# A change to a kernel

A Trainium2 kernel in Tile. Each change is traced through the code before it is run; then its result is given, and at the end why.

## The inputs

From the reference program:

~~~python
kernel_name = 'mk_adj_preln_d2_adj_128_2a0b0d'
def setup_inputs(seed: int = 0):
    np.random.seed(seed)
    _w = jnp.asarray
    def _rec_inputs():
        import jax
        import jax.numpy as jnp
        _gk = jax.random.key(seed)
        x = -0.000929 + 1 * jax.random.normal(jax.random.fold_in(_gk, 1), (3327, 128), jnp.float32)
        _w = (1.0 + jnp.arange(3327, dtype=jnp.float32)) ** -0.5
        _w = _w / _w.mean()
        _pij = jnp.clip(0.00240457 * _w[:, None] * _w[None, :], 0.0, 1.0)
        _a = jax.random.uniform(jax.random.fold_in(_gk, 2), (3327, 3327)) < _pij
        _af = _a.astype(jnp.float32)
        adj = _af
        return x, adj
    x, adj = _rec_inputs()
    def _L0_gnn_setup():
        import jax, jax.numpy as jnp
        import numpy as np
        N, C_IN, C_OUT = (8192, 128, 128)
        BN_EPS = 1e-05
        EDGE_PROB = 0.004
        key = jax.random.key(seed)
        k1, k2, k3, k4, k5, k6 = jax.random.split(key, 6)
        node_features = jax.random.normal(k1, (N, C_IN), dtype=jnp.float32)
        adjacency_matrix = (jax.random.uniform(k2, (N, N)) < EDGE_PROB).astype(jnp.float32)
        s = 1.0 / np.sqrt(C_IN)
        W_n = jax.random.uniform(k3, (C_OUT, C_IN), jnp.float32, -s, s)
        b_n = jax.random.uniform(k4, (C_OUT,), jnp.float32, -s, s)
        W_c = jax.random.uniform(k5, (C_OUT, C_IN), jnp.float32, -s, s)
        b_c = jax.random.uniform(k6, (C_OUT,), jnp.float32, -s, s)
        gamma = jnp.ones((C_OUT,), jnp.float32)
        beta = jnp.zeros((C_OUT,), jnp.float32)
        return {'node_features': node_features, 'adjacency_matrix': adjacency_matrix, 'W_n': W_n, 'b_n': b_n, 'W_c': W_c, 'b_c': b_c, 'gamma': gamma, 'beta': beta}
    _L0_gnn_all = _L0_gnn_setup()
    _L0_gnn_in = {k: v for k, v in _L0_gnn_all.items() if k in ('W_n', 'b_n', 'W_c', 'b_c', 'gamma', 'beta', )}
    del _L0_gnn_all
    def _L1_gnn_setup():
        import jax, jax.numpy as jnp
        import numpy as np
        N = 1024
        D = 128
        H = 8
        key = jax.random.key(seed)
        ks = jax.random.split(key, 7)
        s = (D * H) ** (-0.5)
        return {'x': jax.random.normal(ks[0], (N, D), dtype=jnp.float32), 'spatial_encoding': jax.random.normal(ks[1], (N, N), dtype=jnp.float32), 'edge_encoding': jax.random.normal(ks[2], (N, N), dtype=jnp.float32), 'Wq': jax.random.normal(ks[3], (D * H, D), dtype=jnp.float32) * s, 'Wk': jax.random.normal(ks[4], (D * H, D), dtype=jnp.float32) * s, 'Wv': jax.random.normal(ks[5], (D * H, D), dtype=jnp.float32) * s, 'Wo': jax.random.normal(ks[6], (D, D * H), dtype=jnp.float32) * s}
    _L1_gnn_all = _L1_gnn_setup()
    _L1_gnn_in = {k: v for k, v in _L1_gnn_all.items() if k in ('Wq', 'Wk', 'Wv', 'Wo', )}
    del _L1_gnn_all
    return {
        "x": x,
        "adj": adj,
        "L0_gnn_W_n": _L0_gnn_in["W_n"],
        "L0_gnn_b_n": _L0_gnn_in["b_n"],
        "L0_gnn_W_c": _L0_gnn_in["W_c"],
        "L0_gnn_b_c": _L0_gnn_in["b_c"],
        "L0_gnn_gamma": _L0_gnn_in["gamma"],
        "L0_gnn_beta": _L0_gnn_in["beta"],
        "L1_gnn_Wq": _L1_gnn_in["Wq"],
        "L1_gnn_Wk": _L1_gnn_in["Wk"],
        "L1_gnn_Wv": _L1_gnn_in["Wv"],
        "L1_gnn_Wo": _L1_gnn_in["Wo"],
    }
~~~

## The kernel

This version passes the check below. Parts that the changes do not touch are left out, as marked.

~~~python
import math
from contextlib import ExitStack
import concourse.bass as bass
import concourse.tile as tile
from concourse import bass_isa, mybir
from concourse.masks import make_identity
from concourse._compat import with_exitstack
F32 = mybir.dt.float32
F32R = mybir.dt.float32r
I32 = mybir.dt.int32
AF = mybir.ActivationFunctionType
ALU = mybir.AluOpType
AX = mybir.AxisListType
PSUM = bass.MemoryType.PSUM
DRAM = bass.MemoryType.DRAM
N = 3327
D = 128
H = 8
P = 128
NC = 26
T = N * D
NP = NC * P
NB = 512
G = 4
EPS = 1e-5
HALF = 0.5 / math.sqrt(D)
SAFE = 30.0
SU = NC // 2
WC = 19
CH = 4 * NP // D
NG = D // G
EARLY = 3
def pieces(r):
    return [(p0, p1) for p0, p1 in ((0, r // 16 * 16), (r // 16 * 16, r)) if p1 > p0]
# ... lines 35 to 52 left out
):
# ... lines 54 to 58 left out
    blocks = [(n0, min(NB, N - n0)) for n0 in range(0, N, NB)]
    const = ctx.enter_context(tc.tile_pool(name="const", bufs=1))
    dram = ctx.enter_context(tc.tile_pool(name="dram", bufs=1, space=DRAM))
    TP = T + P
    qT = dram.tile([2 * H, TP], F32, name="qT")
    kT = dram.tile([2 * H, TP], F32, name="kT")
    sT = dram.tile([1, T + H], F32, name="sT")
    v1 = dram.tile([TP, H + 1], F32, name="v1")
    att = dram.tile([TP, H], F32, name="att")
    wd = dram.tile([NC - WC, P, N], F32, name="wd")
    xd = dram.tile([NP, D], F32, name="xd")
    hd = dram.tile([P, NP], F32, name="hd")
# ... lines 71 to 74 left out
    ident = const.tile([P, P], F32, name="ident")
    make_identity(nc, ident)
    ones = const.tile([P, P], F32, name="ones")
    nc.vector.memset(ones, 1.0)
    eps = const.tile([P, 1], F32, name="eps")
    nc.vector.memset(eps, EPS)
    wqk = [const.tile([P, H * D], F32, name=n) for n in ("wq", "wk", "wv")]
    wo = const.tile([P, H, D], F32, name="wo")
    amax = const.tile([P, NC], F32, name="amax")
    norm = const.tile([1, 4], F32, name="norm")
    flag = const.tile([1, 1], I32, name="flag")
    low = const.tile([P, 1], F32, name="low")
    LAG = 2
    PRE = 2
    FROM = 4
    qkp = ctx.enter_context(tc.tile_pool(name="qk", bufs=1))
    ksp = ctx.enter_context(tc.tile_pool(name="ks", bufs=1))
    def tile_set(x):
        q = qkp.tile([P, NP], F32R, name=f"q{x}")
        k = qkp.tile([P, NC, P], F32R, name=f"k{x}")
        v = qkp.tile([P, G, NC, H + 1], F32, name=f"v{x}")
        nc.vector.memset(v[96:, :, NC - 1, :], 0.0)
        return q, k, v
    sets = [tile_set(x) for x in range(2)]
    def q_loads(q, p0, d):
        qs = qT[:, bass.ds(d * N, NP)].rearrange("(a h) n -> a h n", h=H)
        return [(q[p0 + i * H : p0 + (i + 1) * H].bitcast(F32), qs[i // 2]) for i in range(4)]
    def k_loads(k, p0, d, n0, n):
        cols = bass.ds(d * N + n0, n)
        return [
            (k[p0 + i * 2 * H : p0 + (i + 1) * 2 * H].bitcast(F32), kT[:, cols])
            for i in range(2)
        ]
    def loads(tiles, d, alone=False):
        q, k, v = tiles
        W = NC * (H + 1)
        vd = v1b[bass.ds(d, G), :]
        vs = v.rearrange("p b c h -> p b (c h)")
        def dma(*args):
            return lambda: nc.sync.dma_start(*args)
        def batch(b):
            return d + b if b else d
        qs = [
            (lambda a=a: nc.scalar.dma_start(*a)) if alone else dma(*a)
            for b in range(G) for a in q_loads(q, 32 * b, batch(b))
        ]
        vv = [
            dma(vs[p0:p1], vd[:, p0 * W : p1 * W].rearrange("b (p w) -> p b w", w=W))
            for p0, p1 in ((0, 112), (112, P - 1))
        ]
        vv.append(dma(
            vs[P - 1 : P, :, : W - (H + 1)],
            vd[:, (P - 1) * W :].rearrange("b (o w) -> o b w", o=1),
        ))
        todo = []
        for half in range(2):
            if alone and half == 0:
                todo += [qs.pop(0) for _ in range(len(qs))]
            ks = ksp.tile([P, NP // 2], F32R, name="ks")
            for b in range(G):
                todo += [
                    dma(*a)
                    for a in k_loads(ks, 32 * b, batch(b), half * (NP // 2), NP // 2)
                ]
            todo += vv if half == 0 else []
            todo += [qs.pop(0) for _ in range(2) if qs]
            for c in range(0, NC, 4):
                n = min(4, NC - c)
                def sort(ks=ks, c=c, n=n, half=half):
                    (nc.vector if alone and c % 8 else nc.gpsimd).tensor_copy(
                        k[:, c : c + n, half * 64 : half * 64 + 64],
                        ks.bitcast(F32).rearrange("g (p c) -> g c p", c=NC)[:, c : c + n, :],
                    )
                todo.append(sort)
                if qs:
                    todo.append(qs.pop(0))
        assert not qs
        return todo
    def projection(wk, hj, j, s, e, quick, ov):
        bank = yield
        nc.tensor.matmul(
            bank[:CH], hj, wqk[s][:, e * NB : (e + 1) * NB], start=True, stop=True
        )
        yield
        tok = slice(j * CH * D, (j + 1) * CH * D)
        if s == 2:
            nc.vector.tensor_copy(
                ov[:CH, e * 64 : (e + 1) * 64, :H],
                bank[:CH].rearrange("p (u h) -> p u h", h=H),
            )
            yield
            if e:
                nc.sync.dma_start(
                    v1[tok, :].rearrange("(p u) h -> p u h", u=D), ov[:CH]
                )
            return
        o = wk.tile([P, 2, NB], F32R, name="o")
        if quick:
            nc.scalar.copy(o[:CH, 0], bank[:CH])
            nc.vector.tensor_sub(o[:CH, 1], bank[:CH], o[:CH, 0].bitcast(F32))
        else:
            f = wk.tile([P, NB], F32, name="pf")
            nc.vector.tensor_copy(f[:CH], bank[:CH])
            nc.gpsimd.tensor_copy(o[:CH, 0], f[:CH])
            nc.gpsimd.tensor_tensor(
                o[:CH, 1], f[:CH], o[:CH, 0].bitcast(F32), ALU.subtract
            )
        yield
        for a in range(2):
            g = a * H + e * (H // 2)
            nc.sync.dma_start(
                (qT, kT)[s][g : g + H // 2, tok].rearrange("g (p u) -> p g u", u=D),
                o[:CH, a].bitcast(F32).rearrange("p (h u) -> p h u", u=D),
            )
    def projections(wk, hj, j, quick, ov):
        return [projection(wk, hj, j, s, e, quick, ov) for s in range(3) for e in range(2)]
    def outputs(wk, j):
        r = min(CH, N - j * CH)
        t = wk.tile([P, H, D], F32, name="t4")
        nc.sync.dma_start(
            t[:CH].rearrange("p e j -> p (e j)"), atr[j * CH : (j + 1) * CH, :]
        )
        xj = wk.tile([P, D], F32, name="xj")
        nc.sync.dma_start(xj[:CH], xd[j * CH : (j + 1) * CH, :])
        tT = wk.tile([P, H, P], F32, name="t4")
        def turn(e):
            bank = yield
            pt = bank.rearrange("p (i q) -> p i q", i=4)
            for i in range(4):
                nc.tensor.transpose(pt[:, i, :CH], t[:CH, 4 * e + i, :], ident[:CH, :CH])
            yield
            nc.vector.tensor_copy(tT[:, 4 * e : 4 * e + 4, :CH], pt[:, :, :CH])
            yield
        def last():
            bank = yield
            for e in range(H):
                nc.tensor.matmul(
                    bank[:CH, :D], tT[:, e, :CH], wo[:, e, :], start=(e == 0), stop=(e == H - 1)
                )
            yield
            y = wk.tile([P, D], F32, name="y")
            nc.vector.tensor_add(y[:CH], bank[:CH, :D], xj[:CH])
            yield
            for p0, p1 in pieces(r):
                nc.sync.dma_start(out[j * CH + p0 : j * CH + p1, :], y[p0:p1])
        return [turn(0), turn(1), last()]
    def drive(part, bank=None):
        if bank is not None:
            next(part)
            part.send(bank)
        else:
            next(part, None)
    with tc.tile_pool(name="l0", bufs=1) as l0, tc.tile_pool(
        name="l0adj", bufs=3
    ) as ap, tc.tile_pool(name="l0s", bufs=2) as sp, tc.tile_pool(
        name="l0p", bufs=1, space=PSUM
    ) as pp:
        xs = l0.tile([P, NC, D], F32, name="xs")
        A = l0.tile([P, NC, D], F32, name="A")
        B = l0.tile([P, NC, P], F32, name="B")
        C = l0.tile([P, NC, P], F32, name="C")
        A2, B2, C2 = (t.rearrange("p c d -> p (c d)") for t in (A, B, C))
        junk = l0.tile([P, N], mybir.dt.bfloat16, name="junk")
        deg = l0.tile([P, NC], F32, name="deg")
        rdeg = l0.tile([P, NC], F32, name="rdeg")
        wn = l0.tile([P, D], F32, name="wn")
        wc = l0.tile([P, D], F32, name="wc")
        cols = l0.tile([P, 4], F32, name="cols")
        bias = l0.tile([P, 1], F32, name="bias")
        acc = [pp.tile([P, NB], F32, name=f"acc{i}") for i in range(len(blocks))]
        aside = pp.tile([P, NB], F32, name="aside")
# ... lines 246 to 249 left out
        for p0, p1 in pieces(N - (NC - 1) * P):
# ... lines 251 to 260 left out
        st = l0.tile([P, NC, 6], F32, name="ln_st")
        mv = l0.tile([P, NC, 2], F32, name="ln_mv")
        sd = l0.tile([P, NC], F32, name="ln_sd")
        rs = l0.tile([P, NC], F32, name="ln_rs")
        mr = l0.tile([P, NC], F32, name="ln_mr")
        def stats(i, root=True):
            cs = range(4 * i, min(NC, 4 * i + 4))
            for c in cs:
                nc.vector.bn_stats(st[:, c, :], xs[:, c, :])
            for c in cs:
                nc.vector.bn_aggr(mv[:, c, :], st[:, c, :])
            if root:
                roots(4 * i, min(NC, 4 * i + 4))
        def roots(c0, c1):
            nc.scalar.activation(sd[:, c0:c1], mv[:, c0:c1, 1], AF.Sqrt, bias=eps)
        def factors(c0, c1):
            nc.vector.reciprocal(rs[:, c0:c1], sd[:, c0:c1])
            nc.vector.scalar_tensor_tensor(
                mr[:, c0:c1], mv[:, c0:c1, 0], -1.0, rs[:, c0:c1], ALU.mult, ALU.mult
            )
        def normalise(i, dst):
            factors(4 * i, min(NC, 4 * i + 4))
            for c in range(4 * i, min(NC, 4 * i + 4)):
                nc.scalar.activation(
                    dst[:, c, :], xs[:, c, :], AF.Relu,
                    bias=mr[:, c : c + 1], scale=rs[:, c : c + 1],
                )
        def turned(i, src, bank):
            n = min(4, NC - 4 * i)
            pt = bank.rearrange("p (i q) -> p i q", i=4)
            for j in range(n):
                nc.tensor.transpose(pt[:, j, :], src[:, 4 * i + j, :], ident)
            return pt[:, :n, :], slice(4 * i, 4 * i + n)
        NQ = (NC + 3) // 4
# ... lines 295 to 300 left out
        def beside(x):
            if x < NQ:
                pt, cs = turned(x, A, aside)
                nc.scalar.copy(B[:, cs, :], pt)
            elif x < 2 * NQ:
                n0 = (x - NQ) * NB
                w = min(NB, NP - n0)
                nc.tensor.matmul(
                    aside[:, :w], wc, B2[:, n0 : n0 + w], start=True, stop=True
                )
                nc.scalar.activation(
                    C2[:, n0 : n0 + w], aside[:, :w], AF.Identity, bias=bias
                )
            elif x < 2 * NQ + 4:
                i = x - 2 * NQ
                sq = sp.tile([P, NB], F32, name="sq")
                w = wqk[i // 2][:, i % 2 * NB : (i % 2 + 1) * NB]
                nc.gpsimd.tensor_tensor(sq, w, w, ALU.mult)
                nc.tensor.matmul(aside[:1, :], ones[:, :1], sq, start=True, stop=True)
                nc.vector.tensor_reduce(norm[:, i : i + 1], aside[:1, :], AX.X, ALU.max)
        def spread(i):
            n = min(4, NC - 4 * i)
            cs = slice(4 * i, 4 * i + n)
            z = sp.tile([P, 4], F32, name="z")
            nc.vector.tensor_scalar(z[:, :n], deg[:, cs], 0.0, None, ALU.is_equal)
            nc.vector.tensor_add(deg[:, cs], deg[:, cs], z[:, :n])
            nc.vector.reciprocal(rdeg[:, cs], deg[:, cs])
            dg = sp.tile([P, 4, P], F32, name="dg")
            for j in range(n):
                nc.gpsimd.tensor_scalar(
                    dg[:, j, :], ident, rdeg[:, 4 * i + j : 4 * i + j + 1], None, ALU.mult
                )
            nc.tensor.matmul(
                aside[:, : n * P], ones, dg[:, :n, :].rearrange("p i q -> p (i q)"),
                start=True, stop=True,
            )
            nc.scalar.copy(B2[:, 4 * i * P : (4 * i + n) * P], aside[:, : n * P])
        for c in range(NC):
            a = ap.tile([P, 7 * NB], F32, name="a")
# ... lines 340 to 353 left out
            i = c - 2 * NQ - 5
            if 0 <= i < NQ - 2 and 4 * i + 4 <= c:
                spread(i)
        spread(NQ - 2)
        weights = []
        for y, (n0, w) in enumerate(blocks[:EARLY]):
            a = ap.tile([P, 7 * NB], F32, name="a")
# ... lines 361 to 363 left out
        def weigh_early():
            a7, n0, w = weights.pop(0)
            nc.scalar.activation(a7[:, :, :w], a7[:, :, :w], AF.Exp, bias=low, scale=2.0)
            nc.sync.dma_start(
                wd[:, :, n0 : n0 + w].rearrange("c p n -> p c n"), a7[:, :, :w]
            )
        top = l0.tile([P, 1], F32, name="top")
        nc.vector.tensor_reduce(top, amax, AX.X, ALU.max)
        nc.tensor.transpose(aside[:1, :P], top, ident)
        b = l0.tile([1, 6], F32, name="bound")
# ... lines 374 to 379 left out
        nc.vector.tensor_scalar(
            b[:, 0:1], b[:, 0:1], (1.001 * D * H * HALF) ** 2, None, ALU.mult
        )
        nc.vector.tensor_reduce(b[:, 1:2], aside[:1, :P], AX.X, ALU.max)
        nc.vector.tensor_scalar(b[:, 2:3], b[:, 1:2], -1.0, SAFE / 2, ALU.mult, ALU.add)
        nc.vector.tensor_tensor(b[:, 3:4], b[:, 2:3], b[:, 2:3], ALU.mult)
        nc.vector.tensor_tensor(b[:, 3:4], b[:, 0:1], b[:, 3:4], ALU.is_le)
        nc.vector.tensor_scalar(b[:, 2:3], b[:, 2:3], 0.0, None, ALU.is_ge)
        nc.vector.tensor_tensor(b[:, 2:3], b[:, 2:3], b[:, 3:4], ALU.mult)
        nc.vector.tensor_scalar(flag, b[:, 2:3], -1.0, 1.0, ALU.mult, ALU.add)
        for i in range(2):
            nc.vector.tensor_scalar(
                b[:, 4 + i : 5 + i], b[:, 2:3], 1e30, -1e30, ALU.mult, ALU.add
            )
        nc.tensor.matmul(aside[:, :2], ones[:1, :P], b[:, 4:6], start=True, stop=True)
        nc.vector.tensor_copy(low, aside[:, :1])
        spread(NQ - 1)
        bst = l0.tile([P, NQ, 6], F32, name="bn_st")
        bmv = l0.tile([P, 2], F32, name="bn_mv")
        scale = l0.tile([P, 1], F32, name="bn_scale")
        shift = l0.tile([P, 1], F32, name="bn_shift")
        nc.vector.memset(A2[:, N:NP], 0.0)
        def hidden(i):
            n0, w = blocks[i]
            s = slice(n0, n0 + w)
            nc.vector.tensor_tensor(A2[:, s], acc[i][:, :w], C2[:, s], ALU.add)
            nc.vector.bn_stats(bst[:, i, :], A2[:, s])
        for i, (n0, w) in enumerate(blocks):
# ... lines 408 to 412 left out
            if i in (3, 6):
# ... lines 414 to 422 left out
        def relu(i):
            n0, w = blocks[i]
            s = slice(n0, n0 + w)
            nc.scalar.activation(A2[:, s], A2[:, s], AF.Relu, bias=shift, scale=scale)
        def residual(i):
            pt, cs = turned(i, A, acc[i])
            nc.vector.tensor_add(xs[:, cs, :], xs[:, cs, :], pt)
            nc.sync.dma_start(
                xd.rearrange("(c p) d -> p c d", p=P)[:, cs, :], xs[:, cs, :]
            )
        def second_norm(i, engine):
            for c in range(4 * i, min(NC, 4 * i + 4)):
                engine.tensor_scalar(
                    C[:, c, :], xs[:, c, :], rs[:, c : c + 1], mr[:, c : c + 1],
                    ALU.mult, ALU.add,
                )
        def columns(i, scalar):
            pt, cs = turned(i, C, acc[i])
            if scalar:
                nc.scalar.activation(B[:, cs, :], pt, AF.Relu)
            else:
                nc.vector.tensor_scalar(B[:, cs, :], pt, 0.0, None, ALU.max)
        def keep_columns(i0, i1):
            s = slice(4 * i0 * P, min(NC, 4 * i1) * P)
            nc.sync.dma_start(hd[:, s], B2[:, s])
        ov0 = l0.tile([P, D, H + 1], F32, name="ov0")
        nc.gpsimd.memset(ov0, 1.0)
        def project_now(j, banks):
            todo = projections(sp, B2[:, j * CH : (j + 1) * CH], j, True, ov0)
            for p, b in zip(todo, banks):
                drive(p, b)
            for p in todo:
                drive(p)
                drive(p)
# ... lines 457 to 468 left out
        residual(2)
        project_now(0, [acc[j] for j in (6, 5, 4, 0)] + [aside, acc[1]])
        first = loads(sets[0], 0, True)
        for start in first:
            start()
        for i in range(4, NQ):
            relu(i)
        for i in range(2, NQ):
# ... lines 477 to 483 left out
        for i in range(1, NQ):
            columns(i, i % 2 == 0)
        keep_columns(0, NQ)
        project_now(1, [acc[j] for j in (0, 1, 2, 3, 4, 5)])
        weigh_early()
    def weigh(tiles, av, w, e, b, c, first, last):
        nc.tensor.matmul(
            av[32 * b : 32 * b + H + 1, :w], tiles[2][:, b, c, :], e,
            start=first, stop=last,
        )
    def finish(rp, av, d0, n0, w):
        avs = rp.tile([P, NB], F32, name="avs")
        nc.vector.tensor_copy(avs[:, :w], av[:, :w])
        yield
        J = 4 if w == NB else 3
        R = w // J
        pt = av.rearrange("p (j q) -> p j q", j=4)
# ... lines 501 to 506 left out
        ri = rp.tile([P, G, 4], F32, name="ri")
        nc.vector.tensor_scalar(ri[:R, :, :J], pv[:R, :, :J, H], 1e-30, None, ALU.max)
        nc.vector.reciprocal(ri[:R, :, :J], ri[:R, :, :J])
        o = rp.tile([P, G, 4, H], F32, name="oq")
# ... lines 511 to 523 left out
    def rows_of(c):
        return min(P, N - c * P)
    with tc.tile_pool(name="zero", bufs=1) as zp:
        z = zp.tile([P, H], F32, name="zeros")
        nc.gpsimd.memset(z, 0.0)
        nc.gpsimd.dma_start(att[T:, :], z)
    def attention():
        with tc.tile_pool(name="adj", bufs=4) as ap, tc.tile_pool(
            name="adw", bufs=3
        ) as wp, tc.tile_pool(name="exd", bufs=3) as ep, tc.tile_pool(
            name="exf", bufs=4
        ) as fp, tc.tile_pool(
            name="res", bufs=2
        ) as rp, tc.tile_pool(name="wk", bufs=2) as wk, tc.tile_pool(
            name="wk1", bufs=1
        ) as wk1, tc.tile_pool(name="psc", bufs=3, space=PSUM) as psc, tc.tile_pool(
            name="pav", bufs=1, space=PSUM
        ) as pav:
            avs2 = [pav.tile([P, NB], F32, name=f"av{x}") for x in range(2)]
            for av in avs2:
                nc.vector.memset(av, 0.0)
            ov = wk1.tile([P, D, H + 1], F32, name="ov")
            nc.gpsimd.memset(ov, 1.0)
            if True:
# ... lines 548 to 551 left out
                def at(i):
                    return i * G
                def pairs(s):
                    last = s == SU - 1
                    plain = [(j // 2, j % 2) for j in range(3 * s, 3 * s + 3 - last)]
                    rest = [(WC + s // 2, 1 - s % 2)]
                    return plain, rest + ([(NC - 1, 0)] if last else [])
# ... lines 559 to 569 left out
                def fetch(x):
                    while wanted and wanted[0][0] <= x:
                        _, kind, i, y, c = wanted.pop(0)
                        n0, w = blocks[y]
                        if kind:
                            a = wp.tile([P, NB], F32, name="wt")
                            nc.sync.dma_start(a[:, :w], wd[c - WC, :, n0 : n0 + w])
                        else:
                            a = ap.tile([P, 2, NB], F32, name="at")
                            n = min(2, WC - 2 * c)
                            nc.sync.dma_start(
                                a[:, :n, :w], adjr[:, 2 * c : 2 * c + n, n0 : n0 + w]
                            )
                        have[kind, i, y, c] = a
                def product(i, y, c, half):
                    q, k, _ = sets[i % 2]
                    n0, w = blocks[y]
                    we = w + w % 2
                    p = psc.tile([P, 2, NB], F32, name="s")
                    for x in range(2):
                        rs = slice(64 * half + 32 * x, 64 * half + 32 * x + 32)
                        nc.tensor.matmul(
                            p[:, x, :we], k[rs, c, :], q[rs, n0 : n0 + we],
                            start=True, stop=True,
                        )
                    return p
                waiting, ending, pending = [], [], []
                late = None
                def more_weights(i, y, s):
                    k, phase = s // 3, s % 3
                    if i or y + 1 >= len(blocks) or y + 1 < EARLY or k > 3:
                        return
                    n0, w = blocks[y + 1]
                    c = WC + 2 * k
                    n = min(2, NC - c)
                    if phase == 0:
                        have["w"] = wk.tile([P, 2, NB], F32, name="t4")
                        nc.sync.dma_start(
                            have["w"][:, :n, :w], adjr[:, c : c + n, n0 : n0 + w]
                        )
                    elif phase == 1:
                        a = have["w"][:, :n, :w]
                        nc.scalar.activation(a, a, AF.Exp, bias=low, scale=2.0)
                    else:
                        nc.sync.dma_start(
                            wd[c - WC : c - WC + n, :, n0 : n0 + w].rearrange("c p n -> p c n"),
                            have["w"][:, :n, :w],
                        )
                def beside(i, y, s):
                    if (y, s) == (0, 3) and i + 2 < NG:
                        j = i + 2
                        hj = wk.tile([P, CH], F32, name="hj")
                        nc.sync.dma_start(hj, hd[:, j * CH : (j + 1) * CH])
                        extra.extend(projections(wk, hj, j, False, ov))
                    if (y, s) == (2, 12) and i:
                        extra.extend(outputs(wk, i - 1))
                    if s in (6, 9) and extra:
                        drive(extra[0], avs2[(i * len(blocks) + y + 1) % 2])
                    if s in (7, 10) and extra:
                        drive(extra[0])
                    if s in (8, 11) and extra:
                        drive(extra.pop(0))
                extra = []
                def second(part):
                    (i, y, s), es = waiting[0]
                    n0, w = blocks[y]
                    av = avs2[(i * len(blocks) + y) % 2]
                    ps = sum(pairs(s), [])
                    for j in (0, 1) if part == 0 else (2, 3):
                        c, half = ps[j]
                        for x in range(2):
                            weigh(
                                sets[i % 2], av, w, es[j][:, x, :w], 2 * half + x, c,
                                s == 0 and part == 0, s == SU - 1 and part == 1,
                            )
                    if part:
                        waiting.pop(0)
                        if s == SU - 1:
                            ending.append(finish(rp, av, at(i), n0, w))
                def step():
                    for g in ending[:1]:
                        if next(g, g) is g:
                            ending.pop(0)
                for x, (i, y, s) in enumerate(steps):
                    n0, w = blocks[y]
                    fetch(x + PRE)
                    k = x - i * SU * len(blocks) - FROM
                    if k == 0 and i + 1 < NG:
                        pending = loads(sets[(i + 1) % 2], at(i + 1))
                        total = len(pending)
                    while pending and (total - len(pending)) * (SU * len(blocks) - FROM - 4) <= k * total:
                        pending.pop(0)()
                    more_weights(i, y, s)
                    due = len(waiting) == LAG
                    plain, rest = pairs(s)
                    d = ep.tile([P, 3, 2, NB], F32, name="d")
                    es = [d[:, j] for j in range(len(plain))]
                    def add(j, p):
                        c = plain[j][0]
                        nc.vector.scalar_tensor_tensor(
                            d[:, j, :, :w], p[:, :, :w], HALF,
                            have[0, i, y, c // 2][:, c % 2, :w]
                            .unsqueeze(1).to_broadcast([P, 2, w]),
                            ALU.mult, ALU.add,
                        )
                    def weighted(c, half):
                        f = fp.tile([P, 2, NB], F32, name="f")
                        p = product(i, y, c, half)
                        nc.scalar.activation(
                            f[:, :, :w], p[:, :, :w], AF.Exp, bias=low, scale=2.0 * HALF
                        )
                        nc.gpsimd.tensor_tensor(
                            f[:, :, :w], f[:, :, :w],
                            have[1, i, y, c][:, :w].unsqueeze(1).to_broadcast([P, 2, w]),
                            ALU.mult,
                        )
                        es.append(f)
# ... lines 687 to 693 left out
                    beside(i, y, s)
                    add(1, product(i, y, *plain[1]))
                    if len(rest) > 1:
                        weighted(*rest[1])
                    else:
                        add(2, product(i, y, *plain[2]))
                    if due:
                        second(1)
                    def late(d=d, w=w, n=len(plain)):
                        flat = d[:, :n].rearrange("p j x n -> p (j x) n")[:, :, :w]
                        nc.scalar.activation(flat, flat, AF.Exp, bias=low, scale=2.0)
                    waiting.append(((i, y, s), es))
                late()
                while waiting:
                    second(0)
                    step()
# ... lines 710 to 716 left out
    def attention_shifted():
        with tc.tile_pool(name="shq", bufs=1) as shp, tc.tile_pool(
            name="adjs", bufs=2
        ) as ap, tc.tile_pool(name="exs", bufs=4) as ep, tc.tile_pool(
            name="ress", bufs=2
        ) as rp, tc.tile_pool(name="pscs", bufs=3, space=PSUM) as psc, tc.tile_pool(
            name="pavs", bufs=1, space=PSUM
        ) as pav:
            avs2 = [pav.tile([P, NB], F32, name=f"avs{x}") for x in range(2)]
# ... lines 726 to 729 left out
            with tc.For_i(0, D, G) as d0:
                for start in loads(tiles, d0):
                    start()
                sh = shp.tile([P, N], F32, name="sh")
# ... lines 734 to 738 left out
                for y, (n0, w) in enumerate(blocks):
# ... lines 740 to 742 left out
                    def retire():
                        c, e = waiting.pop(0)
                        for b in range(G):
                            weigh(tiles, av, w, e[:, b, :w], b, c, c == 0, c == NC - 1)
                    for c in range(NC):
                        if c % 2 == 0:
                            a = ap.tile([P, 2, NB], F32, name="ats")
                            nc.sync.dma_start(a[:, :, :w], adjr[:, c : c + 2, n0 : n0 + w])
                        e = ep.tile([P, G, NB], F32, name="e")
# ... lines 752 to 754 left out
                        for b0 in range(0, G, 2):
                            s = psc.tile([P, 2, NB], F32, name="ss")
# ... lines 757 to 768 left out
                            nc.vector.scalar_tensor_tensor(
                                e[:r, b0 : b0 + 2, :w],
                                s[:r, :, :w],
                                HALF,
# ... lines 773 to 775 left out
                        nc.scalar.activation(e[:r, :, :w], e[:r, :, :w], AF.Exp, scale=2.0)
                        waiting.append((c, e))
                        if len(waiting) > LAG:
                            retire()
                    while waiting:
                        retire()
                    for _ in finish(rp, av, d0, n0, w):
                        pass
    def general():
        with tc.tile_pool(name="gw", bufs=2) as wk, tc.tile_pool(name="gv", bufs=1) as gv, tc.tile_pool(
            name="gp", bufs=1, space=PSUM
        ) as gp:
            banks = [gp.tile([P, NB], F32, name=f"g{i}") for i in range(6)]
            ov = gv.tile([P, D, H + 1], F32, name="gov")
            nc.gpsimd.memset(ov, 1.0)
            for j in range(NG):
                hj = wk.tile([P, CH], F32, name="hj")
                nc.sync.dma_start(hj, hd[:, j * CH : (j + 1) * CH])
                for p, b in zip(projections(wk, hj, j, True, ov), banks):
                    drive(p, b)
                    drive(p)
                    drive(p)
        with tc.tile_pool(name="sh", bufs=1) as sh, tc.tile_pool(
            name="shw", bufs=2
        ) as shw, tc.tile_pool(name="shp", bufs=2, space=PSUM) as shp, tc.tile_pool(
            name="sht", bufs=1, space=PSUM
        ) as sht:
            with tc.For_i(0, D, 1) as d:
                q8 = sh.tile([4 * H, NP], F32R, name="q8")
                k8 = sh.tile([4 * H, NP], F32R, name="k8")
                for args in q_loads(q8, 0, d) + k_loads(k8, 0, d, 0, NP):
                    nc.sync.dma_start(*args)
                big = sh.tile([P, NC, 4], F32, name="big")
                nc.vector.memset(big, 0.0)
                for c in range(NC):
                    r = rows_of(c)
                    a = shw.tile([P, N], F32, name="sa")
                    nc.sync.dma_start(a[:r], adj[c * P : c * P + r, :])
                    for i, m0 in enumerate(range(0, N, 2 * NB)):
                        w = min(2 * NB, N - m0)
                        p = shp.tile([P, 2 * NB], F32, name="sp")
# ... lines 817 to 824 left out
                        nc.vector.scalar_tensor_tensor(
                            a[:r, m0 : m0 + w], p[:r, :w], HALF, a[:r, m0 : m0 + w],
                            ALU.mult, ALU.add,
                        )
                        nc.vector.tensor_reduce(
                            big[:r, c, i : i + 1], a[:r, m0 : m0 + w], AX.X, ALU.max
                        )
                most = sh.tile([P, NC], F32, name="most")
                nc.vector.tensor_reduce(most, big, AX.X, ALU.max)
                pt = sht.tile([NC, P], F32, name="st")
                nc.tensor.transpose(pt, most, ident)
                shift = sh.tile([NC, P], F32, name="shift")
                nc.scalar.mul(shift, pt, -1.0 / HALF)
                nc.sync.dma_start(
                    sT[:, bass.ds(d * N, (NC - 1) * P)].rearrange(
                        "o (c p) -> (o c) p", p=P
# ... lines 841 to 848 left out
        with tc.tile_pool(name="gw2", bufs=2) as wk, tc.tile_pool(
            name="gp2", bufs=1, space=PSUM
        ) as gp:
            banks = [gp.tile([P, NB], F32, name=f"h{i}") for i in range(3)]
# ... lines 853 to 861 left out
def kernel(**inputs):
# ... lines 863 to 867 left out
    def padded(m):
        return np.concatenate([m, np.zeros((NC * P - N, N), m.dtype)])
    def by_h(w):
        return w.reshape(D, H, D).transpose(2, 1, 0).reshape(D, H * D)
# ... lines 872 to 888 left out
    args = [
        nc.dram_tensor(n, v.shape, mybir.dt.from_np(v.dtype), kind="ExternalInput").ap()
        for n, v in arrays.items()
    ]
    out = nc.dram_tensor("out", (N, D), F32, kind="ExternalOutput").ap()
# ... lines 894 to 898 left out
~~~

## The check

Each version is built for the chip and then run in the instruction-level simulator with its race detector on. The run must end, and the outputs must be finite and agree with the reference within bounds. A version can fail by a data race, a semaphore race, a deadlock, NaN or inf, wrong values, a read of memory that it has not written, or a refusal by the build. The simulator fills memory that was never written with NaN and refuses most reads of bytes that still belong to an earlier tile. Tile gives a tile its slot at its first write; tiles of one tag take their slots in the order in which the code first writes them, while other ready work may be reordered; a deadlock over slots is found when the kernel is built.

## Change 1, to the kernel above

~~~diff
--- before.py
+++ after.py
@@ -83,10 +83,11 @@
     amax = const.tile([P, NC], F32, name="amax")
     norm = const.tile([1, 4], F32, name="norm")
     flag = const.tile([1, 1], I32, name="flag")
-    low = const.tile([P, 1], F32, name="low")
-    LAG = 2
+    low_half = const.tile([P, 2], F32, name="low_half")
+    low = low_half[:, 0:1]
+    LAG = 3
     PRE = 2
-    FROM = 4
+    FROM = [3 * SU] + [LAG + 1] * (NG - 1)
     qkp = ctx.enter_context(tc.tile_pool(name="qk", bufs=1))
     ksp = ctx.enter_context(tc.tile_pool(name="ks", bufs=1))
     def tile_set(x):
@@ -105,31 +106,27 @@
             (k[p0 + i * 2 * H : p0 + (i + 1) * 2 * H].bitcast(F32), kT[:, cols])
             for i in range(2)
         ]
-    def loads(tiles, d, alone=False):
-        q, k, v = tiles
+    def v_loads(v, d):
         W = NC * (H + 1)
         vd = v1b[bass.ds(d, G), :]
         vs = v.rearrange("p b c h -> p b (c h)")
+        return [
+            (vs[p0:p1], vd[:, p0 * W : p1 * W].rearrange("b (p w) -> p b w", w=W))
+            for p0, p1 in ((0, 112), (112, P - 1))
+        ] + [(
+            vs[P - 1 : P, :, : W - (H + 1)],
+            vd[:, (P - 1) * W :].rearrange("b (o w) -> o b w", o=1),
+        )]
+    def loads(tiles, d):
+        q, k, v = tiles
         def dma(*args):
             return lambda: nc.sync.dma_start(*args)
         def batch(b):
             return d + b if b else d
-        qs = [
-            (lambda a=a: nc.scalar.dma_start(*a)) if alone else dma(*a)
-            for b in range(G) for a in q_loads(q, 32 * b, batch(b))
-        ]
-        vv = [
-            dma(vs[p0:p1], vd[:, p0 * W : p1 * W].rearrange("b (p w) -> p b w", w=W))
-            for p0, p1 in ((0, 112), (112, P - 1))
-        ]
-        vv.append(dma(
-            vs[P - 1 : P, :, : W - (H + 1)],
-            vd[:, (P - 1) * W :].rearrange("b (o w) -> o b w", o=1),
-        ))
+        qs = [dma(*a) for b in range(G) for a in q_loads(q, 32 * b, batch(b))]
+        vv = [dma(*a) for a in v_loads(v, d)]
         todo = []
         for half in range(2):
-            if alone and half == 0:
-                todo += [qs.pop(0) for _ in range(len(qs))]
             ks = ksp.tile([P, NP // 2], F32R, name="ks")
             for b in range(G):
                 todo += [
@@ -141,7 +138,7 @@
             for c in range(0, NC, 4):
                 n = min(4, NC - c)
                 def sort(ks=ks, c=c, n=n, half=half):
-                    (nc.vector if alone and c % 8 else nc.gpsimd).tensor_copy(
+                    nc.gpsimd.tensor_copy(
                         k[:, c : c + n, half * 64 : half * 64 + 64],
                         ks.bitcast(F32).rearrange("g (p c) -> g c p", c=NC)[:, c : c + n, :],
                     )
@@ -150,7 +147,7 @@
                     todo.append(qs.pop(0))
         assert not qs
         return todo
-    def projection(wk, hj, j, s, e, quick, ov):
+    def projection(wk, hj, j, s, e, quick, ov, factor):
         bank = yield
         nc.tensor.matmul(
             bank[:CH], hj, wqk[s][:, e * NB : (e + 1) * NB], start=True, stop=True
@@ -169,12 +166,18 @@
                 )
             return
         o = wk.tile([P, 2, NB], F32R, name="o")
+        factor = 1.0 if s else factor
         if quick:
-            nc.scalar.copy(o[:CH, 0], bank[:CH])
-            nc.vector.tensor_sub(o[:CH, 1], bank[:CH], o[:CH, 0].bitcast(F32))
+            nc.scalar.activation(o[:CH, 0], bank[:CH], AF.Copy, scale=factor)
+            nc.vector.scalar_tensor_tensor(
+                o[:CH, 1], bank[:CH], factor, o[:CH, 0].bitcast(F32), ALU.mult, ALU.subtract
+            )
         else:
             f = wk.tile([P, NB], F32, name="pf")
-            nc.vector.tensor_copy(f[:CH], bank[:CH])
+            if s:
+                nc.vector.tensor_copy(f[:CH], bank[:CH])
+            else:
+                nc.vector.tensor_scalar(f[:CH], bank[:CH], factor, None, ALU.mult)
             nc.gpsimd.tensor_copy(o[:CH, 0], f[:CH])
             nc.gpsimd.tensor_tensor(
                 o[:CH, 1], f[:CH], o[:CH, 0].bitcast(F32), ALU.subtract
@@ -186,8 +189,10 @@
                 (qT, kT)[s][g : g + H // 2, tok].rearrange("g (p u) -> p g u", u=D),
                 o[:CH, a].bitcast(F32).rearrange("p (h u) -> p h u", u=D),
             )
-    def projections(wk, hj, j, quick, ov):
-        return [projection(wk, hj, j, s, e, quick, ov) for s in range(3) for e in range(2)]
+    def projections(wk, hj, j, quick, ov, factor):
+        return [
+            projection(wk, hj, j, s, e, quick, ov, factor) for s in (1, 0, 2) for e in range(2)
+        ]
     def outputs(wk, j):
         r = min(CH, N - j * CH)
         t = wk.tile([P, H, D], F32, name="t4")
@@ -354,7 +359,6 @@
             i = c - 2 * NQ - 5
             if 0 <= i < NQ - 2 and 4 * i + 4 <= c:
                 spread(i)
-        spread(NQ - 2)
         weights = []
         for y, (n0, w) in enumerate(blocks[:EARLY]):
             a = ap.tile([P, 7 * NB], F32, name="a")
@@ -369,7 +373,6 @@
             )
         top = l0.tile([P, 1], F32, name="top")
         nc.vector.tensor_reduce(top, amax, AX.X, ALU.max)
-        nc.tensor.transpose(aside[:1, :P], top, ident)
         b = l0.tile([1, 6], F32, name="bound")
         for i in range(2):
             nc.vector.tensor_tensor(
@@ -380,20 +383,19 @@
         nc.vector.tensor_scalar(
             b[:, 0:1], b[:, 0:1], (1.001 * D * H * HALF) ** 2, None, ALU.mult
         )
-        nc.vector.tensor_reduce(b[:, 1:2], aside[:1, :P], AX.X, ALU.max)
-        nc.vector.tensor_scalar(b[:, 2:3], b[:, 1:2], -1.0, SAFE / 2, ALU.mult, ALU.add)
-        nc.vector.tensor_tensor(b[:, 3:4], b[:, 2:3], b[:, 2:3], ALU.mult)
-        nc.vector.tensor_tensor(b[:, 3:4], b[:, 0:1], b[:, 3:4], ALU.is_le)
-        nc.vector.tensor_scalar(b[:, 2:3], b[:, 2:3], 0.0, None, ALU.is_ge)
-        nc.vector.tensor_tensor(b[:, 2:3], b[:, 2:3], b[:, 3:4], ALU.mult)
-        nc.vector.tensor_scalar(flag, b[:, 2:3], -1.0, 1.0, ALU.mult, ALU.add)
-        for i in range(2):
-            nc.vector.tensor_scalar(
-                b[:, 4 + i : 5 + i], b[:, 2:3], 1e30, -1e30, ALU.mult, ALU.add
-            )
-        nc.tensor.matmul(aside[:, :2], ones[:1, :P], b[:, 4:6], start=True, stop=True)
-        nc.vector.tensor_copy(low, aside[:, :1])
-        spread(NQ - 1)
+        def set_flag():
+            nc.tensor.transpose(aside[:1, :P], top, ident)
+            nc.vector.tensor_reduce(b[:, 1:2], aside[:1, :P], AX.X, ALU.max)
+            nc.vector.tensor_scalar(b[:, 2:3], b[:, 1:2], -1.0, SAFE / 2, ALU.mult, ALU.add)
+            nc.vector.tensor_tensor(b[:, 3:4], b[:, 2:3], b[:, 2:3], ALU.mult)
+            nc.vector.tensor_tensor(b[:, 3:4], b[:, 0:1], b[:, 3:4], ALU.is_le)
+            nc.vector.tensor_scalar(b[:, 2:3], b[:, 2:3], 0.0, None, ALU.is_ge)
+            nc.vector.tensor_tensor(b[:, 2:3], b[:, 2:3], b[:, 3:4], ALU.mult)
+            nc.vector.tensor_scalar(flag, b[:, 2:3], -1.0, 1.0, ALU.mult, ALU.add)
+            nc.vector.tensor_scalar(b[:, 4:5], b[:, 2:3], 1e30, -1e30, ALU.mult, ALU.add)
+            nc.vector.tensor_scalar(b[:, 5:6], b[:, 2:3], HALF, None, ALU.mult)
+            nc.tensor.matmul(aside[:, :2], ones[:1, :P], b[:, 4:6], start=True, stop=True)
+            nc.vector.tensor_copy(low_half, aside[:, :2])
         bst = l0.tile([P, NQ, 6], F32, name="bn_st")
         bmv = l0.tile([P, 2], F32, name="bn_mv")
         scale = l0.tile([P, 1], F32, name="bn_scale")
@@ -410,7 +412,11 @@
             nc.tensor.matmul(acc[i][:, :w], wn, B2[:, s], start=True, stop=True)
             if i >= 1:
                 hidden(i - 1)
-            if i in (3, 6):
+            if i in (0, 2):
+                spread(NQ - 2 + i // 2)
+            if i == 3:
+                set_flag()
+            if i in (4, 6):
                 weigh_early()
         hidden(NQ - 1)
         nc.vector.bn_aggr(bmv, bst.rearrange("p i s -> p (i s)"))
@@ -448,7 +454,7 @@
         ov0 = l0.tile([P, D, H + 1], F32, name="ov0")
         nc.gpsimd.memset(ov0, 1.0)
         def project_now(j, banks):
-            todo = projections(sp, B2[:, j * CH : (j + 1) * CH], j, True, ov0)
+            todo = projections(sp, B2[:, j * CH : (j + 1) * CH], j, True, ov0, low_half[:CH, 1:2])
             for p, b in zip(todo, banks):
                 drive(p, b)
             for p in todo:
@@ -468,11 +474,24 @@
         stats(1, False)
         residual(2)
         project_now(0, [acc[j] for j in (6, 5, 4, 0)] + [aside, acc[1]])
-        first = loads(sets[0], 0, True)
-        for start in first:
-            start()
+        q, k, v = sets[0]
+        ks = sets[1][1].rearrange("p c n -> p (c n)")
+        for b in range(G):
+            for args in k_loads(ks, 32 * b, b, 0, NP):
+                nc.sync.dma_start(*args)
+        for args in v_loads(v, 0):
+            nc.sync.dma_start(*args)
         for i in range(4, NQ):
             relu(i)
+        for b in range(G):
+            for args in q_loads(q, 32 * b, b):
+                nc.scalar.dma_start(*args)
+        for x, c in enumerate(range(0, NC, 4)):
+            n = min(4, NC - c)
+            (nc.scalar.copy if x % 2 else nc.gpsimd.tensor_copy)(
+                k[:, c : c + n, :],
+                ks.bitcast(F32).rearrange("g (p c) -> g c p", c=NC)[:, c : c + n, :],
+            )
         for i in range(2, NQ):
             if i > 2:
                 residual(i)
@@ -484,7 +503,6 @@
         for i in range(1, NQ):
             columns(i, i % 2 == 0)
         keep_columns(0, NQ)
-        project_now(1, [acc[j] for j in (0, 1, 2, 3, 4, 5)])
         weigh_early()
     def weigh(tiles, av, w, e, b, c, first, last):
         nc.tensor.matmul(
@@ -530,8 +548,8 @@
     def attention():
         with tc.tile_pool(name="adj", bufs=4) as ap, tc.tile_pool(
             name="adw", bufs=3
-        ) as wp, tc.tile_pool(name="exd", bufs=3) as ep, tc.tile_pool(
-            name="exf", bufs=4
+        ) as wp, tc.tile_pool(name="exd", bufs=4) as ep, tc.tile_pool(
+            name="exf", bufs=5
         ) as fp, tc.tile_pool(
             name="res", bufs=2
         ) as rp, tc.tile_pool(name="wk", bufs=2) as wk, tc.tile_pool(
@@ -616,19 +634,20 @@
                             have["w"][:, :n, :w],
                         )
                 def beside(i, y, s):
-                    if (y, s) == (0, 3) and i + 2 < NG:
-                        j = i + 2
+                    for j in [1, 2] if i == 0 else [i + 2] if i + 2 < NG else []:
+                        if (y, s) != (0 if i else 3 * (j - 1), 3):
+                            continue
                         hj = wk.tile([P, CH], F32, name="hj")
                         nc.sync.dma_start(hj, hd[:, j * CH : (j + 1) * CH])
-                        extra.extend(projections(wk, hj, j, False, ov))
+                        extra.extend(projections(wk, hj, j, False, ov, low_half[:CH, 1:2]))
                     if (y, s) == (2, 12) and i:
                         extra.extend(outputs(wk, i - 1))
-                    if s in (6, 9) and extra:
+                    if s in (8, 11) and extra:
+                        drive(extra[0])
+                    if s in (9, 12) and extra:
+                        drive(extra.pop(0))
+                    if s in (7, 10) and extra:
                         drive(extra[0], avs2[(i * len(blocks) + y + 1) % 2])
-                    if s in (7, 10) and extra:
-                        drive(extra[0])
-                    if s in (8, 11) and extra:
-                        drive(extra.pop(0))
                 extra = []
                 def second(part):
                     (i, y, s), es = waiting[0]
@@ -653,11 +672,11 @@
                 for x, (i, y, s) in enumerate(steps):
                     n0, w = blocks[y]
                     fetch(x + PRE)
-                    k = x - i * SU * len(blocks) - FROM
+                    k = x - i * SU * len(blocks) - FROM[i]
                     if k == 0 and i + 1 < NG:
                         pending = loads(sets[(i + 1) % 2], at(i + 1))
                         total = len(pending)
-                    while pending and (total - len(pending)) * (SU * len(blocks) - FROM - 4) <= k * total:
+                    while pending and (total - len(pending)) * (SU * len(blocks) - FROM[i] - 4) <= k * total:
                         pending.pop(0)()
                     more_weights(i, y, s)
                     due = len(waiting) == LAG
@@ -667,16 +686,16 @@
                     def add(j, p):
                         c = plain[j][0]
                         nc.vector.scalar_tensor_tensor(
-                            d[:, j, :, :w], p[:, :, :w], HALF,
+                            d[:, j, :, :w],
                             have[0, i, y, c // 2][:, c % 2, :w]
                             .unsqueeze(1).to_broadcast([P, 2, w]),
-                            ALU.mult, ALU.add,
+                            SAFE / 2, p[:, :, :w], ALU.min, ALU.add,
                         )
                     def weighted(c, half):
                         f = fp.tile([P, 2, NB], F32, name="f")
                         p = product(i, y, c, half)
                         nc.scalar.activation(
-                            f[:, :, :w], p[:, :, :w], AF.Exp, bias=low, scale=2.0 * HALF
+                            f[:, :, :w], p[:, :, :w], AF.Exp, scale=2.0
                         )
                         nc.gpsimd.tensor_tensor(
                             f[:, :, :w], f[:, :, :w],
@@ -691,17 +710,17 @@
                     if due:
                         second(0)
                     step()
-                    beside(i, y, s)
                     add(1, product(i, y, *plain[1]))
                     if len(rest) > 1:
                         weighted(*rest[1])
                     else:
                         add(2, product(i, y, *plain[2]))
+                    beside(i, y, s)
                     if due:
                         second(1)
                     def late(d=d, w=w, n=len(plain)):
                         flat = d[:, :n].rearrange("p j x n -> p (j x) n")[:, :, :w]
-                        nc.scalar.activation(flat, flat, AF.Exp, bias=low, scale=2.0)
+                        nc.scalar.activation(flat, flat, AF.Exp, scale=2.0)
                     waiting.append(((i, y, s), es))
                 late()
                 while waiting:
@@ -769,7 +788,7 @@
                             nc.vector.scalar_tensor_tensor(
                                 e[:r, b0 : b0 + 2, :w],
                                 s[:r, :, :w],
-                                HALF,
+                                1.0,
                                 a[:r, c % 2, :w].unsqueeze(1).to_broadcast([r, 2, w]),
                                 ALU.mult, ALU.add,
                             )
@@ -791,7 +810,7 @@
             for j in range(NG):
                 hj = wk.tile([P, CH], F32, name="hj")
                 nc.sync.dma_start(hj, hd[:, j * CH : (j + 1) * CH])
-                for p, b in zip(projections(wk, hj, j, True, ov), banks):
+                for p, b in zip(projections(wk, hj, j, True, ov, HALF), banks):
                     drive(p, b)
                     drive(p)
                     drive(p)
@@ -823,7 +842,7 @@
                                 start=True, stop=True,
                             )
                         nc.vector.scalar_tensor_tensor(
-                            a[:r, m0 : m0 + w], p[:r, :w], HALF, a[:r, m0 : m0 + w],
+                            a[:r, m0 : m0 + w], p[:r, :w], 1.0, a[:r, m0 : m0 + w],
                             ALU.mult, ALU.add,
                         )
                         nc.vector.tensor_reduce(
@@ -834,7 +853,7 @@
                 pt = sht.tile([NC, P], F32, name="st")
                 nc.tensor.transpose(pt, most, ident)
                 shift = sh.tile([NC, P], F32, name="shift")
-                nc.scalar.mul(shift, pt, -1.0 / HALF)
+                nc.scalar.mul(shift, pt, -1.0)
                 nc.sync.dma_start(
                     sT[:, bass.ds(d * N, (NC - 1) * P)].rearrange(
                         "o (c p) -> (o c) p", p=P
~~~

### Trace

1. Hunks in diff order.
 - `low` becomes column 0 of `low_half`; `LAG` 2→3; `FROM` becomes a list: 39, then 4s.
 - `v_loads` is split out; `loads` loses `alone`; sorts go to gpsimd only.
 - `projection` gets `factor` and scales Q; part order becomes s = 1, 0, 2.
 - `spread(5)`, `spread(6)` and the bound (`set_flag`) move into the block loop; `weigh_early` moves to i = 4, 6.
 - The first group's K is staged in k1 (`sets[1][1]`); `project_now(1)` goes.
 - `exd` 3→4 bufs, `exf` 4→5.
 - `beside` moves to s = 7..12, after the adds; group 1 is projected inside attention.
 - `add` swaps operands with a min at 15; Exp loses `bias=low` and HALF; the shifted path's HALF becomes 1.

2. `low_half`. Both columns are written by `tensor_copy(low_half, aside[:, :2])` in `set_flag`, at i = 3. The first `weigh_early`, which uses `bias=low`, is at i = 4. `project_now(0)` comes after the loop. With the bound met, column 0 is 1e30 − 1e30 = 0 and column 1 is HALF. Is `b` still the bound tile when the closure runs? The outer `for b in range(G)` rebinds it only later. The new outer `x`, `c`, `n`, `k`, `q`, `v` come after the L0 input loading; later printed functions take their own locals. Closed.

3. Moved spreads. `spread(5)` writes B2[:, 2560:3072], after block 0; the matmul reading those columns is block 5. `spread(6)` writes 3072:3328 after block 2, for block 6. The old B contents were consumed by `beside` x < 14 in the c loop. `aside` is used in turn by spread, spread, transpose, matmul; each evacuation precedes the next write in program order, so Tile orders them.

4. Scaling. `factor = 1.0 if s else factor` scales only s = 0, which goes to qT. Old exponent: 2(HALF·qk + a) + 0. New: 2(min(a, 15) + HALF·qk), with a of 0 or 1, the same. The weighted path is exp(2·HALF·qk)·wd, also the same. If the bound fails, Q becomes 0 and the exponent is at most 30, finite. `general` uses a float HALF and rewrites all 32 j; its 1.0 scales and shift of −1.0 agree. Operands: the per-partition scale is [104, 1] against [104, 512] outputs; the Trainium skill allows [P, 1] pointer scales on ScalarE and VectorE. Each new VectorE form has one PSUM tensor: `bank` or `p`. F32R destinations already existed. Copy with a pointer scale is a new form; the skill notes Copy has its own operand handling but states no ban.

5. First K load. `k_loads(ks, 32*b, b, 0, NP)` fills 16 partitions twice per b, hence all 128 over four b. The last read ends at 3·3327 + 3328 = 13309, within the 104·128 = 13312 tokens that `project_now(0)` wrote. The sort reads column p·26 + c for p = 0..127; formerly two halves of 64 did the same. c = 0, 4, …, 24 gives widths 4, …, 4, 2, all 26 chunks. ACT and Pool write disjoint chunks. k1's next write is group 1's sorts, ordered as a write after these reads on the same tile. V rows: partition 127 omits its last 9 values, which `tile_set` zeroed. Closed.

6. Does group 1 reach DRAM before its loads are issued? Projections for j = 1 enter at (0,3), with `hd` already written by `keep_columns`. Each part takes s = 7 (bank), 8, 9 or 10, 11, 12; two parts per block. The sixth part's third drive, the v1 DMA, is at y = 2, s = 12, x = 38. Loads are created at x = 39, at the top of the step. Program order is right by one step, and the DRAM tile carries the dependency. Pacing is 91 − 39 − 4 = 48: the last load issues by k = 48, x = 87, before x = 91. j = 2 enters at (3,3) and ends at (5,12). For i ≥ 1 parts end at (2,12); `outputs` is appended behind the last part that step pops. Closed.

7. LAG 3 against the sets. Group 0's last step, 90, is retired at x = 93. Loads into set 0 start at 91 + 4 = 95. Closed. Slots: `d` lives for x−3..x−1 plus x, 4 of 4. `f`: one per step, two at s = 12; the worst window is 2+1+1+1 = 5 of 5. Closed.

8. PSUM `av`. Block y−1's last step is retired at s = 2 of block y; `finish` begins at s = 3, formerly 2; the borrowed bank is written at s = 7, formerly 6. The spacing is kept, though some of `finish` is left out. The second loan is read at s = 11; the next block's first weigh into that bank is its s = 3. In each quadrant the weigh group opens with start at s = 0, part 0, through halves 0 and 1. No borrowed matmul falls inside an open group.

9. SBUF space, attention phase, in bytes. const: 512+512+32+12288+4096+128+3·32 = 17664. qk: 2·(13312+13312+3744) = 60736. ks 6656. adj 16384, adw 6144, exd 49152, exf 20480. res about 2·(2048+64+512) = 5248. wk 2·(4096+2048+4096+512+512+416) = 23360. wk1 4608. Total 210432; about 208 KiB is usable, so about 2,400 spare. `finish` is partly left out and could hold another tile. Cross-check with the L0 phase, which already fits: 85056 shared + 53248 + 6656 + about 2944 small + 4608 + 43008 + 16448 ≈ 211968. That is above the new attention total, so the printed allocation fits.

10. Epilogue: `while waiting` drains all entries whatever LAG is; `outputs` at (2,12) reads `att` rows up to 13312·i, which needs group i's block 0, finished early in y = 1. Nothing open.

11. No printed line shows a fault. The riskiest access is the load of group 1's K, Q and V, closed by the sixth part ending at x = 38 against `FROM[0] = 3 * SU` = 39. Residual risks are SBUF space through the unseen part of `finish`, and Copy with a pointer scale at build. The forecast is a pass.

Verdict before the run: it passes the check (chance of passing: 82 in 100).

### Result

The version read memory that it had not written, or went out of bounds.

~~~text
RuntimeError: Attempt to read data for sbuf tensor t4_92325 (id: 10585) accessed memory that's potentially conflicting with
  - t4_89363 (line 204, id: 10250)
~~~

## Trying a fix

The message: a read of `t4_92325` met bytes still owned by `t4_89363`, made at line 204. Counting from the hunk headers, that is `tT` in `outputs`; the reader's line is not given. `beside` now has a pop at s = 12, and `outputs` is appended at (2,12) above it. For i = 1..29 the pop takes the sixth projection. For i = 30 and 31, `i + 2 < NG` is false and `extra` was empty, so `if s in (9, 12)` starts `turn(0)` without a bank and discards it. Then `last` reads `tT[:, 0:4]`, never written, from an older `tT`'s slot. Trace step 6 missed these two groups. A repair can queue `outputs` after that step's drives; moving the append keeps the new schedule. The projection entries at s = 3 meet no drive.

~~~diff
--- before.py
+++ after.py
@@ -641,6 +641,4 @@
                         nc.sync.dma_start(hj, hd[:, j * CH : (j + 1) * CH])
                         extra.extend(projections(wk, hj, j, False, ov, low_half[:CH, 1:2]))
-                    if (y, s) == (2, 12) and i:
-                        extra.extend(outputs(wk, i - 1))
                     if s in (8, 11) and extra:
                         drive(extra[0])
@@ -649,4 +647,6 @@
                     if s in (7, 10) and extra:
                         drive(extra[0], avs2[(i * len(blocks) + y + 1) % 2])
+                    if (y, s) == (2, 12) and i:
+                        extra.extend(outputs(wk, i - 1))
                 extra = []
                 def second(part):
~~~

For every i from 1 to 31, `turn(0)` now gets its bank at (3,7), `turn(1)` at (3,10) and `last` at (4,7), so all eight slices of `tT` are written before they are read. Groups 1 to 29 keep the same queue order, and no tile or slot is added. The failing read came at group 30, so most of the attention phase had already run. What remains is the left-out epilogue and the comparison of values, which the abort may have hidden. Chance of passing: 91 in 100.

The patched version passed the check.

The pass confirms that moving the append below the drives cures the fault; the patched version was not run on a chip. Queuing after that step's drives is one repair, not the only one: an append at (2,3), before the step that lends a bank, would also give every part its bank first. No dependency is added; for i = 1 to 29 the two loads in `outputs` are only issued in the code after the sixth part's v1 store instead of before it. Nothing of the change is given up: the drive slots and the longer lag stay, and `outputs` for i = 30 and 31 waits in the queue until (3,7). The left-out epilogue, which the forecast named as open, passed with it. No printed line shows another place to mend.

## Why change 1 failed

The rule comes from the check: most reads of bytes that still belong to an earlier tile are refused, this one among them. A queued part must therefore get its bank before any other drive. Before the change the pop slots were s = 8 and 11, so nothing was driven at s = 12, where `outputs` is queued. A chip (not run) would be harmed: half the contraction for j = 29 and 30 would use stale values.

The trace in hindsight. Step 6 went wrong: "For i ≥ 1 parts end at (2,12); `outputs` is appended behind the last part that step pops." It assumed that every group from 1 on has projections. The printed `[i + 2] if i + 2 < NG else []` gives none for the last two groups, and those were not run by hand.

Step 10 returned to (2,12) but tested only when `att` rows are ready, and closed with "Nothing open"; the drives of the three parts were not counted. Running `beside(30, 2, 12)` line by line shows one bankless drive and a pop.

Step 11's "No printed line shows a fault" was therefore false: the extend, the pop slot and `drive` are all printed. It then ranked the loads behind `FROM[0]` riskiest. The patched version keeps that schedule, the space and the Copy with a pointer scale, and it passed, so those closures stand.

To carry over. When the slots that drive a queue of generators move, run the enqueue step for the last groups too, where the queue may be empty, and check that the first drive of a part appended there is the one that gives it its bank.
